# A change to a kernel

A Trainium2 kernel in raw Bass. Each change is traced through the code before it is run; then its result is given, and at the end why.

## The inputs

The reference program's inputs, by name, type and shape:

~~~text
x: float32 [64, 64, 128]
ctx_1024: float32 [64, 64, 128]
g_xattn: float32 [2]
g_ffn: float32 [2]
L0_xattn_Wq: float32 [128, 128]
L0_xattn_Wk: float32 [128, 128]
L0_xattn_Wv: float32 [128, 128]
L0_xattn_Wo: float32 [128, 128]
L0_ffn_ln1_w: float32 [2, 128]
L0_ffn_ln1_b: float32 [2, 128]
L0_ffn_ln2_w: float32 [2, 128]
L0_ffn_ln2_b: float32 [2, 128]
L0_ffn_wq: float32 [2, 128, 128]
L0_ffn_wk: float32 [2, 128, 128]
L0_ffn_wv: float32 [2, 128, 128]
L0_ffn_wo: float32 [2, 128, 128]
L0_ffn_bq: float32 [2, 128]
L0_ffn_bk: float32 [2, 128]
L0_ffn_bv: float32 [2, 128]
L0_ffn_bo: float32 [2, 128]
L0_ffn_gate_w: float32 [2, 128, 8]
L0_ffn_gate_b: float32 [2, 8]
L0_ffn_e_w1: float32 [2, 8, 128, 512]
L0_ffn_e_b1: float32 [2, 8, 512]
L0_ffn_e_w2: float32 [2, 8, 512, 128]
L0_ffn_e_b2: float32 [2, 8, 128]
L1_xattn_Wi_w: float32 [8, 384]
L1_xattn_Wi_b: float32 [8]
L1_xattn_Wf_w: float32 [8, 384]
L1_xattn_Wf_b: float32 [8]
L1_xattn_gn_w: float32 [128]
L1_xattn_gn_b: float32 [128]
L1_ffn_weight_int8: int8 [128, 128]
L1_ffn_weight_scale: float32 [128, 1]
L1_ffn_bias: float32 [128]
~~~

## The kernel

This version passes the check below. Parts that the changes do not touch are left out, as marked.

~~~python
from contextlib import ExitStack
import concourse.bass as bass
from concourse import mybir
P = 128
NSEQ, SEQ, D = 64, 64, 128
TOK = NSEQ * SEQ
NT = TOK // P
SPT = P // SEQ
HEADS, HD = 16, 8
MH, MHD = 8, 16
NE, DFF = 8, 512
CH = DFF // P
# ... lines 13 to 48 left out
HALF = NT // 2
DUPS = 4
TERMS = 3
ROW_M = SEQ
ROW_A = ROW_M + TERMS * SPT
ROWS_IN = 3 * P // 4
SPREADS = TERMS * (SPT + 1)
# ... lines 56 to 68 left out
def seen(eng, sem, value):
    if isinstance(value, int) and value <= 0:
        return
    eng.wait_ge(sem, value)
def capped(value, most):
    return min(value, most) if isinstance(value, int) else value
def arrived(t, par, each):
    return (t - par) * (each // 2) + each
def pipeline(eng, steps, n=NT, unroll=4):
# ... lines 78 to 85 left out
    with eng.Fori(head // unroll, n // unroll, 1) as turn:
# ... lines 87 to 106 left out
def chained(eng, segments, hooks=(), n=NT, unroll=4, opening=8):
# ... lines 108 to 120 left out
    def rolled(seg, begin, end):
        with eng.Fori(begin // unroll, end // unroll, 1) as turn:
# ... lines 123 to 141 left out
def build(nc, A, out):
    with ExitStack() as ctx:
# ... lines 144 to 159 left out
        V_END = VBUFS * SPT * HEADS * (HD + 1)
# ... lines 161 to 165 left out
        vst = shared[:, 0:V_END].rearrange("p (b s j g d) -> p b s j g d", b=VBUFS, s=SPT, g=2, d=HD + 1)
# ... lines 167 to 173 left out
        wg_raw = sb("wg_raw", [2 * MH, 3, D])
        wg_wide = sb("wg_wide", [P, 2, PAD + 2 * MH])
        wg_t = wg_wide[:, :, 0:2 * MH]
# ... lines 177 to 195 left out
        rhs_const = sb("rhs_const", [P, MH, SEQ], BF16)
# ... lines 197 to 200 left out
        before = sb("before", [NSEQ, NSEQ])
# ... lines 202 to 223 left out
        kts = sb("kts", [P, 2, SPT, SEQ])
        km = kbd[:, :, :, :].rearrange("p b a n -> p b (a n)").rearrange("p b (s h k) -> p b s h k", s=SPT, h=KM_HEADS)
        obias = sb("obias", [P, LAYERS, D])
        again = sb("again", [P, 2, P])
        v17 = sb("v17", [P, DUPS, MH * (MHD + 1) + VCOLS])
# ... lines 229 to 239 left out
        km16 = shared[:, K_END - 2 * 4 * P:K_END].rearrange("p (b s h k) -> p b s h k", b=2, s=SPT, h=4)
# ... lines 241 to 298 left out
        gates_i = sb("gates_i", [P, NT, MH])
        gates_f = sb("gates_f", [P, NT, MH])
        norm_col = sb("norm_col", [P, NT, MH])
        head_sum = sb("head_sum", [P, 2, MH])
        gtmp = oneh
        lsig = logits
        csum = sb("csum", [P, NT, MH])
        ctil = probs[:, :, 512:1024]
        rhs_all = w12[:, :].bitcast(BF16).rearrange("p (t n) -> p t n", t=NT)
        lhs_all = inner_all[:, 0:NT * P // 2].bitcast(BF16)
# ... lines 309 to 313 left out
        terms = spare[:, 1024:1024 + TERMS * 2 * P].bitcast(BF16).rearrange("p (g j b n) -> p g j b n", g=2, j=TERMS, b=2)
# ... lines 315 to 328 left out
        ps_xa = psum("ps_xa", 1024)
        ps_x, ps_a = ps_xa[:, 0:512], ps_xa[:, 512:1024]
        ps_v = psum("ps_v", 512)
        x_d = nc.dram_tensor("x_rows", (TOK, D), F32, kind="Internal").ap()
        y_d = nc.dram_tensor("y_rows", (YROWS, D), F32, kind="Internal").ap()
        am_d = nc.dram_tensor("am_rows", (2, P, TERMS, 2, SPT, SEQ), BF16, kind="Internal").ap()
        ps_s3 = ps_s[:, :].rearrange("p (r n) -> p r n", r=2)
        ps_xa3 = ps_xa[:, :].rearrange("p (r n) -> p r n", r=2)
        names = """weights_loaded b2b_loaded ffn_w_loaded pool_const setup_t setup_copied dve_setup
        bn_done stat_link vare_ready rstd_ready xn_ready xt_ready xts_ready ctx_used
        log_ready scores_begun proj_ready v_proj k_ready qk_ready kbd_ready vbd_ready scores_ready max_ready shifted_ready probs_ready
        pt_ready pts_ready yt_ready yts_ready o_ready recip_ready y_ready outp_ready x_updated bias_added
        pre_tr pre_sb logits_ps logits_sb pick_link gap_ready route_link route_exp mask_ready rank_ps slot_link onehots_ready apart_ready act_onehots turn_link inv_used rows_known slots_cast xa_stored turn_tr turn_x turn_w1 turn_w2 turn_hid turn_gelu turn_out turn_y xg0_loaded xg1_loaded xg2_loaded xg3_loaded y0_stored y1_stored y2_stored y3_stored hmean_ready seqlog_ready
        place_ps place_link tables_ready w1s_ready w2s_ready hs_ready quad_hid quad_gelu quad_out quad_added
        rows_ps rows_added
        xg_tr cg_tr xg_sb cg_sb gates_ps gates_sb gate_link gexp_ready gln_ready
        csum_ps gi_ready lsig_ready gate_step at_ps mt_ps nm_ready a_ready d_ready ctil_ready qcopy_ready col_ready sum_ready cent_ready sqsum_ready gained emd_ready
        vb16_ready gn_link square_ready gve_ready gstd_ready nbias_ready late_loaded x0_loaded x1_loaded x2_loaded x3_loaded inner_scaled inner_ready row_done stats_done first_done second_done biased fin_link qb_ready amax_ready amrow_ps
        scale_ps scale_ready q8_ready q8t_ps q8t_ready acc8_ready o1_ready o3_ready xb_ready xd_ready
        ctx0_loaded ctx1_loaded out_stored """
        S = {n: sem(n) for n in names.split()}
        ctx_loaded = [S["ctx0_loaded"], S["ctx1_loaded"]]
        x_loaded = [S["x0_loaded"], S["x1_loaded"], S["x2_loaded"], S["x3_loaded"]]
        xg_loaded = [S["xg0_loaded"], S["xg1_loaded"], S["xg2_loaded"], S["xg3_loaded"]]
        y_stored = [S["y0_stored"], S["y1_stored"], S["y2_stored"], S["y3_stored"]]
        fetched = [sem("fetched%d" % t) for t in range(RING)]
# ... lines 355 to 362 stand in the diff
        NORM1 = MLSTM + ACT_GROUPS * SUB
        FIRST, EARLY = NT // 4, 20
        CH_CROSS, CH_CROSS2, CH_EARLY, CH_LATE, CH_PRE0, CH_SELF1 = range(6)
        CH_PRE1, CH_M0, CH_M1, CH_N0, CH_N1 = (CH_SELF1 + NGROUP + k for k in range(5))
        AT_MEANS, AT_ROOT, AT_RSTD = NT - 2, NT - 1, NT
        AT_MEANS2, AT_ROOT2, AT_RSTD2 = NT + 7, NT + 8, NT + 9
        ATT = {"x": 0, 0: NT, 1: 2 * NT, "m": 3 * NT}
        TB = {"x": 0, 0: NT, 1: 2 * NT}
        UPD = {"x": 0, 0: NT, 1: 2 * NT, "m": 3 * NT}
        NCHUNK = 4
        CHUNK = NT // NCHUNK
        x_v = A["x"].rearrange("(t s) i d -> (s i) t d", s=SPT)
        ctx_v = A["ctx_1024"].rearrange("(t s) i d -> t (s i) d", s=SPT)
        out_v = out.rearrange("(u v s) i d -> u (s i) v d", v=QT, s=SPT)
        CONSTS = []
        block = ctx.enter_context(nc.Block())
        ROUTE_EXP = 12
        ROUTE_COUNTS = ROUTE_EXP + 3
        ROUTE_LINKS = ROUTE_COUNTS + 6
        STAT_LINKS = 6
        FIN = NCH
        XD = (NB - ACT_GROUPS) * SUB
        PICK_LINKS, SLOT_LINKS = 22, 16
        PLACE_TABLES = 14
        q8ps = [bank[:, :].bitcast(BF16)[:, 0:QW] for bank in (ps_x, ps_a)]
# ... lines 388 to 418 left out
                small_loads.append((wself[:, l, k, :], A["L0_ffn_" + name.lower()][l, :, :]))
        for l in range(LAYERS):
            small_loads.append((gatew[:, l, :], A["L0_ffn_gate_w"][l, :, :]))
        small_loads.append((wg_raw[0:MH, :, :], A["L1_xattn_Wi_w"].rearrange("h (k d) -> h k d", k=3)))
        small_loads.append((wg_raw[MH:2 * MH, :, :], A["L1_xattn_Wf_w"].rearrange("h (k d) -> h k d", k=3)))
        small_loads.append((w8[:, :], A["L1_ffn_weight_int8"]))
        small_loads.append((b2w[:, :], A["L0_ffn_e_b2"][1, :, :]))
        N_WLOADS = len(small_loads)
        LATE_EACH = -(-N_WLOADS // (2 * SUB - 2))
        @block.sync
        def _(sp):
            x3 = x_res[:, :].rearrange("p (t d) -> p t d", d=D)
            def x_load(q):
                a, b = q * (NT // 4), (q + 1) * (NT // 4)
                sp.dma_start(x3[:, a:b, :], x_v[:, a:b, :]).then_inc(x_loaded[q], 16)
            def late_loads(k):
                for dst, src in small_loads[k * LATE_EACH:(k + 1) * LATE_EACH]:
                    sp.dma_start(dst, src).then_inc(S["late_loaded"], 16)
            def ctx_load(base):
                def fn(t, par):
                    seen(sp, S["ctx_used"], base + t - 1)
                    sp.dma_start(ctx_in[:, par, :], ctx_v[bass.ds(t, 1), :, :].rearrange("a p d -> p (a d)")
                                 ).then_inc(ctx_loaded[par], 16)
                return fn
            def dup_load(t, par, slot):
# ... lines 444 to 464 stand in the diff
                sp.dma_start(w2[:, :, :, :], A["L0_ffn_e_w2"][l, :, :, :].rearrange("e (c p) d -> p e c d", p=P)
                             ).then_inc(S["ffn_w_loaded"], 16)
            first_ctx = ctx_load(0)
            x_load(0)
            first_ctx(0, 0)
            first_ctx(1, 1)
            for q in range(1, 4):
                x_load(q)
            for t in range(2, 2 * SUB):
                first_ctx(t, t % 2)
                late_loads(t - 2)
            sp.dma_start(b2b[:, :, :], A["L0_ffn_e_b2"][0:1, :, :].to_broadcast([P, NE, D])
                         ).then_inc(S["b2b_loaded"], 16)
            with sp.Fori(SUB, NT // 2, 1) as turn:
                for u in range(2):
                    first_ctx(turn * 2 + u, u)
            expert_load(0)
            sp.wait_ge(S["xn_ready"], PRE0 + NT)
            sp.dma_start(x_d.rearrange("(t p) d -> p t d", p=P), h_t.rearrange("p (t d) -> p t d", d=D)
                         ).then_inc(S["xa_stored"], 16)
            def turn_store(t, par, slot_):
                sp.wait_ge(S["turn_y"], t + 1)
                sp.dma_start(y_d[bass.ds(t * TURN, TURN), :], ty[:, slot_, :]).then_inc(y_stored[slot_], 16)
            pipeline(sp, [(0, turn_store, XBUFS)], NTURN)
            sp.wait_ge(S["second_done"], NT)
            for half in range(2):
                a, b = half * (NT // 2), (half + 1) * (NT // 2)
                sp.dma_start(ctx_rows[:, a * D:b * D].rearrange("p (a d) -> p a d", d=D),
                             ctx_v[a:b, :, :].rearrange("a p d -> p a d")).then_inc(ctx_loaded[half], 16)
            expert_load(1)
            sp.wait_ge(S["quad_out"], NQUAD)
            def fill_rhs(g):
                sp.dma_start(rhs_all[0:ROWS_IN, g * HALF:(g + 1) * HALF, :],
                             rhs_const[0:ROWS_IN, :, :].rearrange("p h n -> p (h n)").unsqueeze(1)
                             .to_broadcast([ROWS_IN, HALF, MH * SEQ])).then_inc(filled[g], 16)
            def fill_lhs(g):
                sp.dma_start(lhs_all[0:ROWS_IN, g * HALF * P:(g + 1) * HALF * P].rearrange("p (t c) -> p t c", c=P),
                             lhs_const[0:ROWS_IN, :].unsqueeze(1).to_broadcast([ROWS_IN, HALF, P])).then_inc(filled[g], 16)
            fill_rhs(0)
            for t in range(DUPS):
                dup_load(t, t % 2, t)
            sp.wait_ge(S["rows_ps"], NB)
# ... lines 507 to 514 stand in the diff
            def store(t, par):
                sp.wait_ge(S["o3_ready"], t + 1)
                sp.dma_start(out_v[bass.ds(t, 1), :, :, :].rearrange("a p v d -> p (a v) d"),
                             x_res[:, bass.ds(t * QW, QW)].rearrange("p (v d) -> p v d", v=QT)
                             ).then_inc(S["out_stored"], 16)
            pipeline(sp, [(0, store)], NT // QT)
            sp.wait_ge(S["out_stored"], 16 * (NT // QT))
        @block.gpsimd
        def _(pool):
            n = [0]
            def fresh(ins):
                n[0] += 1
                ins.then_inc(S["pool_const"], 1)
                pool.wait_ge(S["pool_const"], n[0])
            def select(ap, pattern, base, mult, cmp=ALU.is_ge, fill=0.0):
                fresh(pool.affine_select(out=ap, in_=ap, compare_op=cmp, fill=fill, base=base,
                                         pattern=pattern, channel_multiplier=mult))
            fresh(pool.memset(ident[:, :], 0.0))
            select(ident[:, :], [[-1, P]], 0, 1, ALU.not_equal, 1.0)
            fresh(pool.memset(ones_row[:, :], 1.0))
            fresh(pool.memset(wg_wide[:, :, :], 0.0))
            fresh(pool.memset(gate_wide[:, :], 0.0))
            CONSTS.append(n[0])
            def head_mask(buf, hh, hd, width, rows_):
                for part_no in range(P // rows_):
# ... lines 540 to 577 left out
            def other_constants():
# ... lines 579 to 583 left out
                for s_ in range(SPT):
# ... lines 585 to 587 left out
                for s_ in range(SPT):
                    part = lhs_const[:, s_ * SEQ:(s_ + 1) * SEQ]
                    select(part, [[-1, SEQ]], 0, 1, ALU.not_equal, 1.0)
                    for j in range(TERMS):
                        select(part, [[0, SEQ]], -(ROW_M + SPT * j + s_), 1, ALU.not_equal, -1.0)
                fresh(pool.memset(rhs_const[:, :, :], 0.0))
                select(rhs_const[:, :, :], [[0, MH], [1, SEQ]], 0, -1, ALU.is_ge, NEG)
                select(rhs_const[:, :, :], [[0, MH], [0, SEQ]], SEQ - 1, -1, ALU.is_ge, 0.0)
                for j in range(TERMS):
                    select(rhs_const[:, :, :], [[-1, MH], [0, SEQ]], -(ROW_A + MH * j), 1, ALU.not_equal, 1.0)
# ... lines 598 to 611 left out
            def kbd_step(base):
                def fn(t, par):
                    pool.wait_ge(S["qk_ready"], base + t + 1)
                    for g in range(SPT):
# ... lines 616 to 661 left out
            for b in range(XBUFS):
                pool.wait_ge(y_stored[b], 16 * len(range(b, NTURN, XBUFS)))
            straight([(LEAD, normalise), (AHEAD, kbd_after_scores), (0, fetch)])
            def second_weights(t, par):
                seen(pool, S["quad_out"], t - 1)
                e = pool.value_load(expert_of[0:1, bass.ds(t, 1)], min_val=0, max_val=NE - 1)
                pool.tensor_copy(w2s[:, par, :].unsqueeze(1), w2[:, bass.ds(e, 1), :, :].rearrange("p e c d -> p e (c d)")
                                 ).then_inc(S["w2s_ready"], 1)
            pool.wait_ge(S["ffn_w_loaded"], 16 * 4)
# ... lines 671 to 679 left out
            def operands(t, par, slot):
# ... lines 681 to 683 left out
                pool.tensor_tensor(km16[:, par, :, 2:4, :],
                                   h_t[:, bass.ds(t * P, P)].rearrange("p (s k) -> p s k", s=SPT).unsqueeze(2)
                                   .to_broadcast([P, SPT, 2, SEQ]),
                                   kmask4[:, 2:4, :].unsqueeze(1).to_broadcast([P, SPT, 2, SEQ]), ALU.mult)
                pool.tensor_copy(qts[:, par, :], ctx_t[:, bass.ds(t * P, P)]).then_inc(S["qcopy_ready"], 1)
                pool.tensor_copy(v17[:, slot, 0:MH * (MHD + 1)].rearrange("p (h d) -> p h d", h=MH)[:, :, 0:MHD], ctx_dup[:, slot, :].rearrange("p (h d) -> p h d", d=MHD)
# ... lines 690 to 699 left out
            for q in range(NCH):
                pool.wait_ge(S["nbias_ready"], 3 + NCHUNK)
                pool.wait_ge(S["xn_ready"], NORM1 + (q + 1) * CHT)
                pool.tensor_tensor(x3[:, q * CHT:(q + 1) * CHT, :], x3[:, q * CHT:(q + 1) * CHT, :],
                                   rowb[:, R_B1:R_B1 + D].unsqueeze(1).to_broadcast([P, CHT, D]), ALU.add
# ... lines 705 to 712 left out
        def _(act):
# ... lines 714 to 721 left out
            copied(rowb[:, 512:532], ps_v[:, 0:20])
# ... lines 723 to 733 left out
            def evac_t(base, l, vk, both):
                def fn(t, par):
# ... lines 736 to 739 left out
                    else:
                        i = nc.scalar.activation(xts[:, par, :], ps_x[:, 0:P], ACT.Identity,
                                                 bias=vec(vk + 1, l), scale=vec(vk, l))
                    i.then_inc(S["xts_ready"], 1)
                return fn
            def evac_qk(base, l):
                def fn(t, par):
                    act.wait_ge(S["proj_ready"], ATT[base] + t + 1)
                    if l is None and isinstance(t, int):
# ... lines 749 to 762 left out
            def evac_v(base):
                def fn(t, par, slot):
                    act.wait_ge(S["v_proj"], ATT[base] + t + 1)
                    for g in range(2):
                        h_ = slice(64 * g, 64 * g + 64)
                        i = nc.scalar.copy(vst[h_, slot, :, :, g, 0:HD],
                                           ps_x[h_, 2 * P:3 * P].rearrange("p (s j d) -> p s j d", s=SPT, d=HD))
                    i.then_inc(S["vbd_ready"], 1)
                return fn
            def exp_step(base):
                def fn(t, par):
                    act.wait_ge(S["shifted_ready"], ATT[base] + t + 1)
                    for half in range(2):
                        part = slice(512 * half, 512 * half + 512)
                        nc.scalar.activation(probs[:, par, part], shifted[:, par, part], ACT.Exp, scale=HD ** -0.5
                                             ).then_inc(S["probs_ready"], 1)
                return fn
            def evac_pt(base, half):
                def fn(t, par):
                    act.wait_ge(S["pt_ready"], 2 * ATT[base] + 2 * t + 1 + half)
                    nc.scalar.copy(probs_t[:, par, 512 * half:512 * half + 512], ps_v[:, :]).then_inc(S["pts_ready"], 1)
# ... lines 784 to 793 left out
            def pre_affine(g):
                act.wait_ge(S["pre_tr"], g + 1)
                seen(act, S["logits_ps"], g - 1)
                nc.scalar.activation(hx[:, g % 2, :], (ps_x, ps_a)[g % 2][:, :], ACT.Identity, bias=vec(3, 0),
                                     scale=vec(2, 0)).then_inc(S["pre_sb"], 1)
            def seq_affine(g):
                act.wait_ge(S["pre_tr"], NB + g + 1)
                nc.scalar.activation(h_t[:, g * BLK:(g + 1) * BLK], (ps_x, ps_a)[g % 2][:, :], ACT.Identity,
                                     bias=vec(3, 1), scale=vec(2, 1)).then_inc(S["pre_sb"], 1)
            def turn_affine(t, par):
                act.wait_ge(S["turn_tr"], t + 1)
                nc.scalar.activation(txs[:, par, :], (ps_x, ps_a)[par][:, 0:TURN], ACT.Identity, bias=vec(3, 0),
                                     scale=vec(2, 0)).then_inc(S["turn_x"], 1)
# ... lines 807 to 813 left out
            def inverse_root(dst, tmp, src, **scaled):
# ... lines 815 to 817 left out
                return nc.scalar.activation(dst, tmp, ACT.Exp, scale=-0.5)
# ... lines 819 to 824 left out
            def route_exp(l, nr, nt):
# ... lines 826 to 829 left out
                nc.scalar.activation(e21[0:nr, 0:nt], e21[0:nr, 0:nt], ACT.Exp).then_inc(S["route_exp"], 1)
# ... lines 831 to 838 left out
            def act_onehots(n):
# ... lines 840 to 845 left out
                for a, j in enumerate(cols):
                    t = q + STRIDE * j
                    nc.scalar.activation(apart[:, n % 2, a, :], turn_col[:, :], ACT.Abs, bias=slot_half[:, c, t:t + 1],
                                         scale=-1.0).then_inc(S["apart_ready"], 1)
                act.wait_ge(S["apart_ready"], ACT_COLS * (n + 1))
                for a, j in enumerate(cols):
                    t = q + STRIDE * j
                    i = nc.scalar.activation(onehot_a[:, n % 2, j, :], apart[:, n % 2, a, :], ACT.Relu,
                                             bias=row_no[:, t:t + 1], scale=minus_row[:, t:t + 1])
# ... lines 855 to 865 left out
            def context_copy(g):
                act.wait_ge(S["cg_tr"], g + 1)
                nc.scalar.copy(ctx_t[:, g * BLK:(g + 1) * BLK], (ps_v, ps_o)[g % 2][:, :]).then_inc(S["cg_sb"], 1)
# ... lines 869 to 877 left out
            def first_weights(t, par):
                seen(act, S["quad_hid"], t - 1)
                e = act.value_load(expert_of[0:1, bass.ds(t, 1)], min_val=0, max_val=NE - 1)
                nc.scalar.copy(w1s[:, par, :].unsqueeze(1), w1[:, bass.ds(e, 1), :])
# ... lines 882 to 891 left out
            act.wait_ge(S["ffn_w_loaded"], 16 * 4)
            act.wait_ge(S["tables_ready"], 1)
            pipeline(act, [(2, quad_gelu), (0, first_weights)], NQUAD, 2)
            nc.scalar.preload_act_table_set("natural_log_exp_and_others")
            def m_norm(g):
                for t in range(g * SUB, (g + 1) * SUB):
                    nc.scalar.activation(tile(work, t), tile(x_res, t), ACT.Identity, bias=nbias[:, t:t + 1],
                                         scale=rstd[:, t:t + 1]).then_inc(S["xn_ready"], 1)
            def x_copy(g):
                act.wait_ge(S["xg_tr"], g + 1)
                nc.scalar.copy(h_t[:, g * BLK:(g + 1) * BLK], (ps_x, ps_a)[g % 2][:, :]).then_inc(S["xg_sb"], 1)
            row_root(CH_M0, 0, NT // 2)
            act.wait_ge(S["nbias_ready"], 3)
            m_norm(0)
            m_norm(1)
            def softplus(g):
                part = gtmp[:, g * HALF:(g + 1) * HALF, :]
                act.wait_ge(S["gate_link"], g + 1)
                nc.scalar.activation(part, part, ACT.Exp).then_inc(S["gexp_ready"], 1)
                act.wait_ge(S["gexp_ready"], g + 1)
                nc.scalar.activation(part, part, ACT.Ln, bias=1.0).then_inc(S["gln_ready"], 1)
            x_copy(0)
            m_norm(2)
            row_root(CH_M1, NT // 2, NT)
            for g in range(1, NB - 2):
                x_copy(g)
            softplus(0)
# ... lines 919 to 924 stand in the diff
                    i = nc.scalar.activation(km16[:, par, :, h, :], h_t[:, bass.ds(t * P, P)].rearrange("p (s k) -> p s k", s=SPT),
# ... lines 926 to 940 stand in the diff
            def square(t, par):
                act.wait_ge(S["cent_ready"], t + 1)
                seen(act, S["sqsum_ready"], t - 1)
                nc.scalar.activation(squares[:, par, :], tile(h_t, t), ACT.Square).then_inc(S["square_ready"], 1)
            pipeline(act, [(4, copy_col), (1, decay_exp), (5, square), (0, queries)])
            act.wait_ge(S["gve_ready"], 1)
            inverse_root(gtmp[:, :, :], lsig[:, :, :], lsig[:, :, :], scale=1.0 / MHD).then_inc(S["gstd_ready"], 1)
            for q in range(NCHUNK):
                a, b = q * CHUNK, (q + 1) * CHUNK
                act.wait_ge(S["vare_ready"], CH_N0 - NGROUP + q + 1)
                inverse_root(rstd[:, a:b], logs[:, 0, a:b], aggr[:, a:b, 1], bias=eps_col[:, :]).then_inc(S["rstd_ready"], 1)
                act.wait_ge(S["nbias_ready"], 4 + q)
                for t in range(a, b):
                    nc.scalar.activation(tile(inner, t), tile(x_res, t), ACT.Identity, bias=nbias[:, t:t + 1],
                                         scale=rstd[:, t:t + 1]).then_inc(S["xn_ready"], 1)
            def unshift(t, par):
                act.wait_ge(S["qb_ready"], t + 1)
                seen(act, S["q8t_ps"], t - 1)
                nc.scalar.activation(q8[:, par, :], qb[:, par, :], ACT.Identity, bias=magic[:, :]
                                     ).then_inc(S["q8_ready"], 1)
            def evac_q8(t, par):
                act.wait_ge(S["q8t_ps"], t + 1)
                seen(act, S["acc8_ready"], t - 1)
                nc.scalar.copy(q8t[:, par, :], q8ps[par]).then_inc(S["q8t_ready"], 1)
            pipeline(act, [(3, evac_q8), (1, unshift)], NT // QT)
        @block.tensor
        def _(pe):
# ... lines 968 to 974 left out
            mm(ps_v[:, 0:20], ones_row[:, :], rows[:, 512:532]).then_inc(S["setup_t"], 1)
# ... lines 976 to 1007 left out
            def project(base, l):
                w = (lambda k: wx[:, k, :]) if l is None else (lambda k: wself[:, l, k, :])
                def fn(t, par):
                    pe.wait_ge(S["xts_ready"], TB[base] + t + 1)
                    if l is None and isinstance(t, int):
# ... lines 1013 to 1016 left out
            def project_v(base, l):
                w = (lambda k: wx[:, k, :]) if l is None else (lambda k: wself[:, l, k, :])
                def fn(t, par):
                    src = xts[:, par, :] if l is not None else cts[:, par, :]
                    wv = w(2).rearrange("p (j g d) -> p g j d", g=2, d=HD)
                    for s in range(SPT):
# ... lines 1023 to 1028 left out
            def scores(base, masked):
                def fn(t, par):
# ... lines 1031 to 1033 left out
                    for half in range(2 if masked else 0):
                        for s in range(SPT):
                            for r in range(ROWGROUPS):
                                rows_, c = slice(32 * r, 32 * r + 32), 32 + 32 * r - 32 * half
# ... lines 1038 to 1040 left out
                    for s in range(SPT):
                        for r in range(ROWGROUPS):
                            rows_ = slice(32 * r, 32 * r + 32)
# ... lines 1044 to 1047 left out
            def transpose_probs(base, half):
                def fn(t, par):
                    pe.wait_ge(S["probs_ready"], 2 * ATT[base] + 2 * t + 1 + half)
                    seen(pe, S["pts_ready"], 2 * ATT[base] + 2 * t + half)
                    for q in range(HEADS // 4):
                        j = HEADS // 4 * half + q
                        i = nc.tensor.transpose(ps_v[:, q * P:(q + 1) * P], probs[:, par, j * P:(j + 1) * P], ident[:, :])
                    i.then_inc(S["pt_ready"], 1)
                return fn
            def weigh(base):
                def fn(t, par, slot):
                    seen(pe, S["x_updated"], UPD[base] + t)
                    for j in range(HEADS // 2):
                        if j == HEADS // 4:
                            pe.wait_ge(S["pts_ready"], 2 * ATT[base] + 2 * t + 2)
                        for s in range(SPT):
# ... lines 1064 to 1100 left out
            def pre_logits(g):
                pe.wait_ge(S["pre_sb"], g + 1)
                for q in range(SUB):
                    t = (g * SUB + q) % HALF
                    i = mm((ps_o, ps_v)[2 * g // NB][:, t * NE:(t + 1) * NE + PAD], hx[:, g % 2, q * P:(q + 1) * P], gate_wide[:, :], False, True)
# ... lines 1106 to 1111 left out
            def invert(k):
                pe.wait_ge(S["onehots_ready"], k + 1)
                pe.wait_ge(S["act_onehots"], k + 1)
                for j in range(COLS):
                    i = mm(ps_v[:, 0:NTURN], onehot_b[:, k % 4, j, :], onehot_a[:, k % 2, j, :],
# ... lines 1117 to 1127 left out
            def turn_second(t, par, slot_):
                pe.wait_ge(S["turn_gelu"], t + 1)
                if isinstance(t, int):
                    pe.wait_ge(S["turn_w2"], t + 1)
                    seen(pe, S["turn_y"], t - 1)
                for c in range(CH):
                    i = mm((ps_o, ps_v)[par][:, 0:D], gels[:, par, c * TURN:(c + 1) * TURN],
# ... lines 1135 to 1138 left out
            wide = HALF + PAD // NE
            for bank in (ps_o, ps_v):
                mm(bank[:, 0:wide * NE].rearrange("p (t e) -> p t e", e=NE), ones_row[:, :],
                   rows[:, R_GB0:R_GB0 + NE].unsqueeze(1).to_broadcast([1, wide, NE]), True, False)
# ... lines 1143 to 1157 left out
            def context_group(g):
                pe.wait_ge(ctx_loaded[g // (NB // 2)], 8 * NT + 16)
                seen(pe, S["cg_sb"], g - 1)
                for q in range(SUB):
                    i = nc.tensor.transpose((ps_v, ps_o)[g % 2][:, q * P:(q + 1) * P], tile(ctx_rows, g * SUB + q), ident[:, :])
                i.then_inc(S["cg_tr"], 1)
            def gate_product(t, src, part):
                a = 512 * (t // HALF) + 16 * (t % HALF)
# ... lines 1166 to 1201 left out
            def quad_second(t, par):
# ... lines 1203 to 1205 left out
                for c in range(CH):
                    i = mm((ps_o, ps_v)[par][:, 0:QN], w2s[:, par, c * D:(c + 1) * D], gels[:, par, c * QN:(c + 1) * QN],
# ... lines 1208 to 1212 left out
            wide = HALF + PAD // 16
            for g in range(2):
                mm(ps_t[:, 512 * g:512 * g + wide * 16].rearrange("p (t n) -> p t n", n=16), ones_row[:, :],
                   rows[:, R_GI:R_GI + 16].unsqueeze(1).to_broadcast([1, wide, 16]), True, False)
# ... lines 1217 to 1241 left out
            def flat(a, g):
                return a[:, g * HALF:(g + 1) * HALF, :].rearrange("p t h -> p (t h)")
            def turn_inputs(g):
                pe.wait_ge(S["gi_ready"], g + 1)
                nc.tensor.transpose(ps_o[:, g * P:(g + 1) * P], flat(gates_i, g), ident[:, :]).then_inc(S["at_ps"], 1)
            def turn_forgets(g):
                pe.wait_ge(S["lsig_ready"], g + 1)
                nc.tensor.transpose(ps_v[:, g * P:(g + 1) * P], flat(lsig, g), ident[:, :]).then_inc(S["csum_ps"], 1)
            def turn_maxes(g):
                pe.wait_ge(S["nm_ready"], g + 1)
                nc.tensor.transpose(ps_v[:, (2 + g) * P:(3 + g) * P], nm_t[:, g, :], ident[:, :]).then_inc(S["mt_ps"], 1)
            for g in range(NB):
                if g == NB - 3:
                    turn_inputs(0)
                if g == NB - 2:
                    turn_forgets(0)
                i = x_gates(g)
                if g == NB // 2 - 1:
                    i.then_inc(S["gates_ps"], 1)
                if g + 2 < NB:
                    x_group(g + 2)
            i.then_inc(S["gates_ps"], 1)
            turn_inputs(1)
            turn_maxes(0)
            keep_streaming(12)
# ... lines 1267 to 1273 stand in the diff
            def scores16(t, par):
                pe.wait_ge(S["qcopy_ready"], t + 1)
                pe.wait_ge(S["kbd_ready"], ATT["m"] + t + 1)
                seen(pe, S["ctil_ready"], t - 1)
                pe.sem_inc(S["scores_begun"], 1)
                for s in range(SPT):
                    for r in range(2):
                        h_ = slice(64 * r, 64 * r + 64)
# ... lines 1282 to 1296 stand in the diff
                        a = h * (MHD + 1)
                        i = mm((ps_o, ps_v)[par][r, a:a + VCOLS], ctil[r, par, h * SEQ:(h + 1) * SEQ], v17[r, slot, a:a + VCOLS])
                i.then_inc(S["o_ready"], 1)
            pipeline(pe, [(3, weigh16, DUPS), (0, decay_step), (1, scores16)], unroll=8)
            pe.wait_ge(S["amax_ready"], 1)
            nc.tensor.transpose(ps_a[0:1, 0:P], amax[:, :], ident[:, :]).then_inc(S["amrow_ps"], 1)
            pe.wait_ge(S["scale_ready"], 1)
            mm(ps_v[:, 0:1], ones_row[:, :], am1[:, 0:1]).then_inc(S["scale_ps"], 1)
            def q8_transpose(t, par):
                pe.wait_ge(S["q8_ready"], t + 1)
                seen(pe, S["q8t_ready"], t - 1)
                for v in range(QT):
                    i = nc.tensor.transpose(q8ps[par][:, v * P:(v + 1) * P], q8[:, par, v * P:(v + 1) * P], identb[:, :])
                i.then_inc(S["q8t_ps"], 1)
            def q8_product(t, par):
                pe.wait_ge(S["q8t_ready"], t + 1)
                seen(pe, S["o1_ready"], t - 1)
                for v in range(QT):
                    i = mm((ps_o, ps_v)[par][:, v * D:(v + 1) * D], q8t[:, par, v * P:(v + 1) * P], w8t[:, :])
                i.then_inc(S["acc8_ready"], 1)
            pe.wait_ge(S["fin_link"], FIN + 3)
            pipeline(pe, [(4, q8_product), (2, q8_transpose)], NT // QT)
        @block.vector
        def _(dve):
            V = nc.vector
# ... lines 1322 to 1328 left out
            def row_means(k, need, a=0, b=NT, twice=False, done="bn_done"):
# ... lines 1330 to 1335 left out
                c = slice(a, b)
# ... lines 1337 to 1348 left out
            def row_rstd(k, a=0, b=NT, twice=False, bias=False):
                c = slice(a, b)
# ... lines 1351 to 1357 left out
            def quarter_bias(q):
                c = slice(q * CHUNK, (q + 1) * CHUNK)
# ... lines 1360 to 1362 left out
            def norm_step(src, base, tb, scale):
                def fn(t, par):
                    if isinstance(t, int):
                        seen(dve, S["xt_ready"], TB[tb] + t - 1)
                    V.tensor_scalar(xn[:, par, :], tile(src, t), mean[:, bass.ds(t, 1)], scale[:, bass.ds(t, 1)],
# ... lines 1368 to 1375 left out
            def shift_step(base):
                def fn(t, par):
                    dve.wait_ge(S["max_ready"], ATT[base] + t + 1)
                    V.tensor_tensor(shifted[:, par, :].rearrange("p (r h k) -> p r h k", r=ROWGROUPS, k=SEQ), ps_h4,
                                    rowmax[:, par, :].rearrange("p (r h) -> p r h", r=ROWGROUPS).unsqueeze(3)
# ... lines 1381 to 1383 left out
            def y_step(base):
                def fn(t, par):
                    dve.wait_ge(S["o_ready"], ATT[base] + t + 1)
                    o3_ = ps_o[:, 0:HEADS * (HD + 1)].rearrange("p (h d) -> p h d", h=HEADS)
                    V.reciprocal(recip[:, par, :].unsqueeze(2), o3_[:, :, HD:HD + 1]).then_inc(S["recip_ready"], 1)
                    dve.wait_ge(S["recip_ready"], ATT[base] + t + 1)
                    V.tensor_tensor(y[:, par, :].rearrange("p (h d) -> p h d", h=HEADS), o3_[:, :, 0:HD],
                                    recip[:, par, :].unsqueeze(2).to_broadcast([P, HEADS, HD]), ALU.mult
                                    ).then_inc(S["y_ready"], 1)
                return fn
            def add_step(base, dst, scale):
                def fn(t, par):
# ... lines 1396 to 1398 left out
                    V.scalar_tensor_tensor(tile(dst, t), ps_o[:, 3 * P:4 * P], scale, tile(dst, t), ALU.mult, ALU.add
                                           ).then_inc(S["x_updated"], 1)
                return fn
            def attention(base, src, dst, nbase, norm, scale):
                return [(L_OUT + 1, sums_step(dst, "x_updated", UPD[base])), (L_OUT, y_step(base)),
                        (L_SCORES, max_step(base)), (0, norm_step(src, nbase, base, norm)),
                        (L_OUT, add_step(base, dst, scale)), (L_SCORES, shift_step(base))]
            def first_choices():
# ... lines 1407 to 1411 left out
                for h in range(2):
                    t_ = slice(h * HALF, (h + 1) * HALF)
                    scored = (ps_o, ps_v)[h][:, 0:HALF * NE].rearrange("p (t e) -> p t e", e=NE)
                    def wide(v):
                        return v[:, t_].unsqueeze(2).to_broadcast([P, HALF, NE])
                    def first_best(best, hot, src):
                        link(V.tensor_reduce(best[:, t_], src, AXX, ALU.max))
                        link(V.tensor_tensor(hot[:, t_, :], src, wide(best), ALU.is_equal))
                        link(V.scalar_tensor_tensor(cand[:, t_, :], hot[:, t_, :], -float(NE), iota8[:, t_, :], ALU.mult, ALU.add))
                        link(V.tensor_reduce(first[:, t_], cand[:, t_, :], AXX, ALU.min))
                        link(V.tensor_tensor(hot[:, t_, :], cand[:, t_, :], wide(first), ALU.is_equal))
                    dve.wait_ge(S["logits_ps"], (h + 1) * NB // 2)
                    first_best(best1, cw, scored)
                    link(V.scalar_tensor_tensor(logits[:, t_, :], cw[:, t_, :], NEG, scored, ALU.mult, ALU.add))
                    first_best(best2, oneh, logits[:, t_, :])
                    V.tensor_tensor(mask[:, :, t_].rearrange("p e t -> p t e"), cw[:, t_, :], oneh[:, t_, :], ALU.add
# ... lines 1428 to 1441 left out
            def best_two():
# ... lines 1443 to 1447 left out
                r = slice(0, NSEQ)
                lg, c1, c2 = logits[r, 0:1, :], cw[r, 0:1, :], oneh[r, 0:1, :]
                def wide(v):
                    return v[r, 0:1].unsqueeze(2).to_broadcast([NSEQ, 1, NE])
# ... lines 1452 to 1463 left out
                link(V.tensor_tensor(counts[:, :].unsqueeze(1), c1, c2, ALU.add))
# ... lines 1465 to 1488 left out
            def find_slots():
# ... lines 1490 to 1503 left out
                link(V.scalar_tensor_tensor(pos, rank[:, :, :].rearrange("p e t -> p t e"), -1.0,
                                            slot_base[:, :].unsqueeze(1).to_broadcast([P, NT, NE]), ALU.add, ALU.add))
# ... lines 1506 to 1514 left out
                for n in range(PIECES):
                    c, q = divmod(n, STRIDE)
                    seen(dve, S["inv_used"], n - 1)
                    V.tensor_tensor(onehot_b[:, n % 4, :, :], col_no[:, :].unsqueeze(1).to_broadcast([P, COLS, P]),
                                    slot_row[:, c, q::STRIDE].unsqueeze(2).to_broadcast([P, COLS, P]), ALU.is_equal)
# ... lines 1520 to 1533 left out
                V.tensor_scalar(row_from[:, :], ps_v[:, 0:NTURN], float(HALF_ROW), None, ALU.add).then_inc(S["rows_known"], 1)
            def turn_weights(t, par, slot_):
                if isinstance(t, int):
# ... lines 1537 to 1540 left out
                V.tensor_copy(tb2s[:, slot_, :].unsqueeze(1), b2b[:, bass.ds(e, 1), :])
                V.tensor_copy(tw1s[:, par, :].unsqueeze(1), w1[:, bass.ds(e, 1), :]).then_inc(S["turn_w1"], 1)
                V.tensor_copy(tw2s[:, slot_, :].unsqueeze(1), w2[:, bass.ds(e, 1), :, :].rearrange("p e c d -> p e (c d)")
                              ).then_inc(S["turn_w2"], 1)
            def turn_bias(t, par, slot_):
                dve.wait_ge(S["turn_out"], t + 1)
                seen(dve, y_stored[slot_], (t - slot_) * (16 // XBUFS))
                V.tensor_tensor(ty[:, slot_, :], (ps_o, ps_v)[par][:, 0:D], tb2s[:, slot_, :], ALU.add
# ... lines 1549 to 1557 left out
            def x_sums(a, b):
                for q in range(4):
                    part = range(max(a, q * (NT // 4)), min(b, (q + 1) * (NT // 4)))
                    if part:
                        dve.wait_ge(x_loaded[q], 16)
# ... lines 1563 to 1599 left out
            dve.wait_ge(S["ffn_w_loaded"], 16 * 2)
            dve.wait_ge(S["b2b_loaded"], 16)
# ... lines 1602 to 1624 left out
            def make_tables():
# ... lines 1626 to 1640 left out
                link(V.tensor_tensor(chosen_place[:, :, :], chosen[:, :, :],
                                     place_base[:, :].unsqueeze(1).to_broadcast([NSEQ, 2, NE]), ALU.mult))
# ... lines 1643 to 1649 left out
                link(V.tensor_tensor(past[:, :, :], pair_no[:, :, :],
                                     upto_b[0:1, NE:2 * NE].unsqueeze(1).to_broadcast([1, NQUAD, NE]), ALU.is_ge))
# ... lines 1652 to 1654 left out
                def residual(q):
                    c = slice(q * quarter, (q + 1) * quarter)
# ... lines 1657 to 1669 left out
                link(V.tensor_copy(inner[:, :].rearrange("p (q i) -> p q i", i=SEQ),
                                   ps_x[:, 2 * PLACES:2 * PLACES + NSEQ].unsqueeze(2).to_broadcast([P, NSEQ, SEQ])))
                dve.wait_ge(S["tables_ready"], 1)
            make_tables()
            def add_quad(t, par):
# ... lines 1675 to 1678 left out
                for g in range(QUAD):
                    i = V.scalar_tensor_tensor(inner_all[:, bass.ds(q[g], SEQ)], (ps_o, ps_v)[par][:, g * SEQ:(g + 1) * SEQ],
# ... lines 1681 to 1685 left out
            def add_rows(b):
                dve.wait_ge(S["rows_ps"], b + 1)
                c = slice(b * BLK, (b + 1) * BLK)
# ... lines 1689 to 1698 left out
            def m_bias(g):
# ... lines 1700 to 1704 left out
                V.tensor_tensor(xg3, xg3, rowb[:, R_GNB:R_GNB + D].unsqueeze(1).to_broadcast([P, SUB, D]), ALU.add
# ... lines 1706 to 1725 left out
            def gate_step(i):
                steps[0] += 1
                i.then_inc(S["gate_step"], 1)
                dve.wait_ge(S["gate_step"], steps[0])
            def gates_in(g):
                t_ = slice(g * HALF, (g + 1) * HALF)
                dve.wait_ge(S["gates_ps"], g + 1)
                both = ps_t[:, 512 * g:512 * g + HALF * 16].rearrange("p (t k h) -> p t k h", k=2, h=MH)
                V.tensor_copy(gf[:, t_, :], both[:, :, 1, :]).then_inc(S["gates_sb"], 1)
                dve.wait_ge(S["gates_sb"], g + 1)
                V.scalar_tensor_tensor(gtmp[:, t_, :], gf[:, t_, :], -1.0, gf[:, t_, :], ALU.mult, ALU.min
                                       ).then_inc(S["gate_link"], 1)
                V.tensor_copy(gi[:, t_, :], both[:, :, 0, :]).then_inc(S["gi_ready"], 1)
            def log_gates(g):
                t_ = slice(g * HALF, (g + 1) * HALF)
                dve.wait_ge(S["gln_ready"], g + 1)
                V.scalar_tensor_tensor(lsig[:, t_, :], gf[:, t_, :], 0.0, gtmp[:, t_, :], ALU.min, ALU.subtract
                                       ).then_inc(S["lsig_ready"], 1)
            def running(g):
                dve.wait_ge(S["csum_ps"], g + 1)
                gate_step(V.tensor_tensor_scan(cs_t, again[:, 0, :], ps_v[:, g * P:(g + 1) * P], 0.0, ALU.mult, ALU.add))
                dve.wait_ge(S["at_ps"], g + 1)
                gate_step(V.tensor_tensor(am[:, 0, :], ps_o[:, g * P:(g + 1) * P], cs_t, ALU.subtract))
                gate_step(V.tensor_tensor_scan(am[:, 1, :], again[:, 1, :], am[:, 0, :], 0.0, ALU.add, ALU.max))
            def split_terms(g):
                value = am
                for j in range(TERMS):
                    gate_step(V.tensor_copy(terms[:, g, j, :, :], value))
                    if j < TERMS - 1:
                        gate_step(V.tensor_tensor(rest, value, terms[:, g, j, :, :], ALU.subtract))
# ... lines 1756 to 1782 left out
            def centre(t, par):
                dve.wait_ge(S["col_ready"], t + 1)
                o = (ps_o, ps_v)[par][:, 0:MH * (MHD + 1)].rearrange("p (h d) -> p h d", h=MH)
                V.tensor_reduce(head_sum[:, par, :], o[:, :, 0:MHD], AXX, ALU.add).then_inc(S["sum_ready"], 1)
                dve.wait_ge(S["sum_ready"], t + 1)
                V.scalar_tensor_tensor(tile(h_t, t).rearrange("p (h d) -> p h d", h=MH),
                                       head_sum[:, par, :].unsqueeze(2).to_broadcast([P, MH, MHD]), -1.0 / MHD,
                                       o[:, :, 0:MHD], ALU.mult, ALU.add).then_inc(S["cent_ready"], 1)
            def square_sum(t, par):
                dve.wait_ge(S["square_ready"], t + 1)
                V.tensor_reduce(lsig[:, bass.ds(t, 1), :].rearrange("p a h -> p (a h)"),
                                squares[:, par, :].rearrange("p (h d) -> p h d", h=MH), AXX, ALU.add
                                ).then_inc(S["sqsum_ready"], 1)
            pipeline(dve, [(2, ctil_step), (4, centre), (6, square_sum)])
            def head_norms():
# ... lines 1798 to 1808 left out
                dve.wait_ge(S["emd_ready"], 1)
                link(V.tensor_tensor(col, col, flat(csum), ALU.max))
# ... lines 1811 to 1817 left out
                def apply(q):
                    part = gtmp[:, q * CHUNK:(q + 1) * CHUNK, :].rearrange("p t h -> p (t h)")
                    y3 = h_t[:, q * w:(q + 1) * w].rearrange("p (n d) -> p n d", d=MHD)
                    link(V.tensor_tensor(y3, y3, part.unsqueeze(2).to_broadcast([P, CHUNK * MH, MHD]), ALU.mult))
# ... lines 1822 to 1856 left out
            V.reciprocal(xscale[:, 1:2], ps_v[:, 0:1]).then_inc(S["fin_link"], 1)
            V.tensor_copy(xscale[:, 0:1], ps_v[:, 0:1]).then_inc(S["fin_link"], 1)
# ... lines 1859 to 1863 left out
            def dequantise(t, par):
                dve.wait_ge(S["acc8_ready"], t + 1)
                seen(dve, S["o3_ready"], t - 1)
                V.scalar_tensor_tensor(o1[:, par, :].rearrange("p (v d) -> p v d", v=QT),
                                       (ps_o, ps_v)[par][:, 0:QW].rearrange("p (v d) -> p v d", v=QT), xscale[:, 0:1],
                                       rowb[:, R_WS:R_WS + D].unsqueeze(1).to_broadcast([P, QT, D]), ALU.mult, ALU.mult
# ... lines 1870 to 1894 left out
~~~

## The check

Each version is built for the chip and then run in the instruction-level simulator with its race detector on. The run must end, and the outputs must be finite and agree with the reference within bounds. A version can fail by a data race, a semaphore race, a deadlock, NaN or inf, wrong values, a read of memory that it has not written, or a refusal by the build. The simulator fills memory that was never written with NaN and refuses most reads of bytes that still belong to an earlier tile. The race detector takes semaphore waits and drains, with what follows from them, as order. Queue order serves between TensorE's matmuls and transposes, except in the row-tile case below; on another engine it does not order a compute instruction's write after an earlier compute instruction's read, whatever the distance. It also counts as data races, when nothing orders them, two engines on one PSUM bank and 32-partition quadrant, reads included; two matmuls from different row tiles of one tiling mode into one bank and quadrant; and two Pool instructions in which different Q7 cores both read or both write the same 16 partitions, the cores being counted from each operand's start partition. A wait on an engine's compute instruction covers its earlier compute instructions. Most reads of SBUF or PSUM bytes last written under another tensor's name are refused, padding included.

## Change 1, to the kernel above

~~~diff
--- before.py
+++ after.py
@@ -355,8 +355,18 @@
         dup_loaded, DUP0 = x_loaded, 16
         filled, FILL0 = ctx_loaded, 8 * NT + 16
         am_kept, am_spread = y_stored[1], y_stored[2:4]
+        term_kept, act_spread = x_loaded[0:TERMS], x_loaded[TERMS]
         STORED = [16 * len(range(b, NTURN, XBUFS)) for b in range(XBUFS)]
         GATE_STEPS = 3 + 2 * TERMS - 1
+        def spread_term(eng, g, j, landed):
+            t_ = slice(g * HALF, (g + 1) * HALF)
+            for k in range(SPT):
+                row = ROW_M + SPT * j + k
+                eng.dma_start(rhs_all[row:row + 1, t_, :].rearrange("o t (h n) -> o (t h) n", n=SEQ),
+                              am_d[g, :, j, 1, k, :].unsqueeze(0)).then_inc(landed, 16)
+            eng.dma_start(lhs_all[ROW_A + MH * j:ROW_A + MH * (j + 1), g * HALF * P:(g + 1) * HALF * P]
+                          .rearrange("h (t c) -> h t c", c=P),
+                          am_d[g, :, j, 0, :, :].rearrange("(t h) s n -> h t (s n)", h=MH)).then_inc(landed, 16)
         def SPLIT(g):
             return (g + 1) * GATE_STEPS
         CROSS, SELF0, PRE0, SELF1, PRE1, MLSTM = (k * NT for k in range(6))
@@ -444,21 +454,17 @@
                 seen(sp, S["vb16_ready"], t + 1 - DUPS)
                 sp.dma_start(ctx_dup[:, slot, :], ctx_v[bass.ds(t, 1), :, :].rearrange("a p d -> p (a d)")
                              ).then_inc(dup_loaded[slot], 16)
-            def spread(g):
+            def keep_terms(g):
+                for j in range(TERMS):
+                    sp.wait_ge(S["gate_step"], SPLIT(g) - 2 * (TERMS - 1 - j))
+                    sp.dma_start(am_d[g, :, j, :, :, :].rearrange("p b s n -> p (b s n)"),
+                                 terms[:, g, j, :, :].rearrange("p b n -> p (b n)")).then_inc(term_kept[j], 16)
+            def spread(g, n):
                 sp.wait_ge(filled[g], FILL0 + 32)
-                sp.wait_ge(S["gate_step"], SPLIT(g))
-                sp.dma_start(am_d[g, :, :, :, :, :].rearrange("p j b s n -> p (j b s n)"),
-                             terms[:, g, :, :, :].rearrange("p j b n -> p (j b n)")).then_inc(am_kept, 16)
-                sp.wait_ge(am_kept, STORED[1] + 16 * (g + 1))
-                t_ = slice(g * HALF, (g + 1) * HALF)
-                for j in range(TERMS):
-                    for k in range(SPT):
-                        row = ROW_M + SPT * j + k
-                        sp.dma_start(rhs_all[row:row + 1, t_, :].rearrange("o t (h n) -> o (t h) n", n=SEQ),
-                                     am_d[g, :, j, 1, k, :].unsqueeze(0)).then_inc(am_spread[g], 16)
-                    sp.dma_start(lhs_all[ROW_A + MH * j:ROW_A + MH * (j + 1), g * HALF * P:(g + 1) * HALF * P]
-                                 .rearrange("h (t c) -> h t c", c=P),
-                                 am_d[g, :, j, 0, :, :].rearrange("(t h) s n -> h t (s n)", h=MH)).then_inc(am_spread[g], 16)
+                keep_terms(g)
+                for j in range(n):
+                    sp.wait_ge(term_kept[j], 16 + 16 * (g + 1))
+                    spread_term(sp, g, j, am_spread[g])
             def expert_load(l):
                 sp.dma_start(w1[:, :, :], A["L0_ffn_e_w1"][l, :, :, :].rearrange("e d f -> d e f")
                              ).then_inc(S["ffn_w_loaded"], 16)
@@ -507,8 +513,8 @@
             fill_lhs(0)
             fill_lhs(1)
             fill_rhs(1)
-            spread(0)
-            spread(1)
+            spread(0, TERMS - 1)
+            spread(1, TERMS)
             with sp.Fori(1, NT // DUPS, 1) as turn:
                 for u in range(DUPS):
                     dup_load(turn * DUPS + u, u % 2, u)
@@ -919,6 +925,9 @@
             x_copy(NB - 2)
             x_copy(NB - 1)
             softplus(1)
+            act.wait_ge(filled[0], FILL0 + 32)
+            act.wait_ge(term_kept[TERMS - 1], 32)
+            spread_term(nc.scalar, 0, TERMS - 1, act_spread)
             def queries(t, par):
                 seen(act, S["scores_ready"], ATT["m"] + t - 1)
                 for h in range(2):
@@ -926,15 +935,15 @@
                                              ACT.Copy, scale=kmask4[:, h, 0:1])
                 i.then_inc(S["kbd_ready"], 1)
             def decay_exp(t, par):
-                if isinstance(t, int) and t == 1:
-                    act.wait_ge(S["mt_ps"], 2)
-                    nc.scalar.activation(csum[:, :, :].rearrange("p t h -> p (t h)"), ps_v[:, 2 * P:4 * P], ACT.Exp, scale=-1.0
-                                         ).then_inc(S["emd_ready"], 1)
                 act.wait_ge(S["a_ready"], t + 1)
                 seen(act, S["ctil_ready"], t - 1)
                 nc.scalar.activation(probs[:, par, 0:512], ps_t[:, par * 512:(par + 1) * 512], ACT.Exp).then_inc(S["d_ready"], 1)
             def copy_col(t, par):
                 act.wait_ge(S["o_ready"], ATT["m"] + t + 1)
+                if isinstance(t, int) and t == 1:
+                    act.wait_ge(S["mt_ps"], 2)
+                    nc.scalar.activation(csum[:, :, :].rearrange("p t h -> p (t h)"), ps_v[:, 2 * P:4 * P], ACT.Exp, scale=-1.0
+                                         ).then_inc(S["emd_ready"], 1)
                 o = (ps_o, ps_v)[par][:, 0:MH * (MHD + 1)].rearrange("p (h d) -> p h d", h=MH)
                 nc.scalar.copy(norm_col[:, bass.ds(t, 1), :].rearrange("p a h -> p (a h)").unsqueeze(2), o[:, :, MHD:MHD + 1]
                                ).then_inc(S["col_ready"], 1)
@@ -1267,7 +1276,9 @@
             turn_forgets(1)
             def decay_step(t, par):
                 if isinstance(t, int) and t in (0, 7):
-                    pe.wait_ge(am_spread[t // 7], STORED[2 + t // 7] + 16 * SPREADS)
+                    if t == 0:
+                        pe.wait_ge(act_spread, 16 + 16 * (SPT + 1))
+                    pe.wait_ge(am_spread[t // 7], STORED[2 + t // 7] + 16 * (SPREADS - (SPT + 1 if t == 0 else 0)))
                 seen(pe, S["d_ready"], t - 1)
                 mm(ps_t[:, par * 512:(par + 1) * 512], lhs_all[0:ROWS_IN, bass.ds(t * P, P)],
                    rhs_all[0:ROWS_IN, bass.ds(t, 1), :].rearrange("p a n -> p (a n)")).then_inc(S["a_ready"], 1)
@@ -1282,15 +1293,15 @@
                         i = mm((ps_s3, ps_xa3)[par][64 * s:64 * s + 64, r, 0:4 * SEQ], qts[h_, par, s * SEQ:(s + 1) * SEQ],
                                km16[h_, par, s, :, :].rearrange("p h k -> p (h k)"))
                 i.then_inc(S["scores_ready"], 1)
-                if isinstance(t, int) and t == 0:
-                    turn_maxes(1)
             def weigh16(t, par, slot):
-                if isinstance(t, int) and t == 1:
+                if isinstance(t, int) and t == 3:
                     pe.wait_ge(S["emd_ready"], 1)
                 pe.wait_ge(S["ctil_ready"], t + 1)
                 pe.wait_ge(S["vb16_ready"], t + 1)
                 seen(pe, S["cent_ready"], t - 1)
                 pe.sem_inc(S["scores_begun"], 1)
+                if isinstance(t, int) and t == 1:
+                    turn_maxes(1)
                 for h in range(MH):
                     for s in range(SPT):
                         r = slice(64 * s, 64 * s + 64)
~~~

### Trace

1. The diff, hunk by hunk.
 - Hunk 1 adds the names `term_kept = x_loaded[0:3]` and `act_spread = x_loaded[3]`. It adds `spread_term(eng, g, j, landed)`, with SPT + 1 = 3 DMAs per call: two rows of `rhs_all` and one block of `lhs_all`, all read from `am_d`.
 - Hunk 2 splits the store of `terms` to `am_d` into three stores, one per term j, counted on `term_kept[j]`. `spread(g, n)` spreads the first n terms.
 - Hunk 3 calls `spread(0, 2)` and `spread(1, 3)` on the sync queue.
 - Hunk 4 has ScalarE issue term 2 of half 0, after waits on `filled[0]` and `term_kept[2]`.
 - Hunk 5 moves the `emd_ready` activation (reads `ps_v[:, 256:512]`, writes `csum`) from `decay_exp(1)` to `copy_col(1)`.
 - Hunk 6 changes the waits of `decay_step(0)`: 16 + 48 on `act_spread`, and 48 fewer on `am_spread[0]`.
 - Hunk 7 moves `turn_maxes(1)` from after `scores16(0)` into `weigh16(1)`, and the `emd_ready` wait from `weigh16(1)` to `weigh16(3)`.

2. Store waits. `SPLIT(g) = (g+1)*GATE_STEPS`, with `GATE_STEPS = 3 + 6 - 1 = 8`. For g = 0 the waits are 8 - 4 = 4, 8 - 2 = 6 and 8. `running` makes steps 1 to 3, and `split_terms` makes copy 0 = 4, subtract = 5, copy 1 = 6, subtract = 7, copy 2 = 8. Each store follows its own copy. For g = 1 the values are 12, 14 and 16, which also match.

3. Shapes. `terms[:, g, j]` is [P, 2, 128], flattened to 256 per partition. `am_d[g, :, j]` is [P, 2, SPT, SEQ] = 256. The spread source `am_d[g, :, j, 1, k, :]` is 128 x 64 into one row of 16 tiles x 8 x 64 = 128 x 64. The spread DMAs have the removed code's shapes, and ScalarE may issue a plain DMA.

4. Counts on `am_spread`. `SPREADS = 3*3 = 9`. Half 0 now gets 2 terms x 3 = 6 DMAs = 96, and the wait asks `STORED[2] + 16*(9 - 3)` = STORED[2] + 96. Half 1 gets 9 DMAs and the wait asks STORED[3] + 144. Both agree.

5. Counts on `term_kept`. Question: what is the base of `x_loaded[j]` at `sp.wait_ge(term_kept[j], 16 + 16 * (g + 1))`? The 16 covers one `x_load(j)`. The first line of hunk 1, however, reads `dup_loaded, DUP0 = x_loaded, 16`, and `dup_load` ends in `.then_inc(dup_loaded[slot], 16)`. So `dup_loaded[0..3]` are the same four semaphores.

6. The increments in sync-queue order are these. `x_load(q)` gives each semaphore 16. `for t in range(DUPS): dup_load(t, t % 2, t)` runs before `spread(0, TERMS - 1)` and gives each 16 more, so 32. `keep_terms(0)` takes `term_kept[0..2]` to 48 and `keep_terms(1)` to 64. The loop `dup_load(turn * DUPS + u, ...)` then adds seven more per slot.

7. First trip, g = 0, j = 0. The wait is for 32. `x_load` plus `dup_load(0)` reach 32 without the term store. The wait can therefore be met without the term store. For g = 1 the wait is for 48, which 16 + 16 + the g = 0 store already meets.

8. Consequence for data. `spread_term(sp, 0, 0, ...)` may then read `am_d[0, :, 0]` while its store is in flight. The Trainium skill (DMA: Bandwidth & Descriptors) says that two DMAs through the same engine or queue are not ordered and that only the full completion count orders them, so being on one queue does not save this. For j = 1 the gap since the store is shorter still.

9. ScalarE's wait is `term_kept[TERMS - 1]` ≥ 32, on `x_loaded[2]`. `x_load(2)` and `dup_load(2)` reach 32 before term 2 is stored. ScalarE's other wait, `filled[0]`, says nothing about `gate_step` 8. Its DMA can therefore read `am_d[0, :, 2]` before the store is even issued, and that DRAM has no earlier writer in the printed code.

10. `act_spread` is `x_loaded[3]`. Its wait is 16 + 48 = 64, yet the contributors are x 16, dup 16 and the spread 48, which makes 80. Two of the three spread DMAs suffice, and later `dup_load(7)` also adds to it.

11. The consumer of `ctx_dup` counts the same semaphores. Its wait line is left out. With base `DUP0 = 16` and 16 per load, slot 0's second load would be awaited at 48, a value that the term store alone supplies. The exact line is unseen, so the verdict does not rest on it.

12. PSUM move, `turn_maxes(1)`. On PE it now precedes the matmuls of `weigh16(1)`, also into `ps_v`. It is a full-height transpose followed by 64-row tiles, which are not row tiles of one mode, so queue order serves. Its own `nm_ready` wait moves with it.

13. Does the `emd_ready` activation meet PE on `ps_v`? In `copy_col(1)` it runs after `o_ready` for t = 1. `weigh16(2)` writes `ps_o`, and `weigh16(3)` waits for `emd_ready`. `centre(1)` on DVE waits for `col_ready`, whose copy follows the activation on ScalarE. The bank is closed on both sides.

14. Do the maxes survive `weigh16(1)`? It writes columns up to 119 + VCOLS of `ps_v`, and the activation reads from 256, so VCOLS must be at most 137. That constant is left out, and the point stays open.

15. Cycle check. `copy_col(1)` is at ScalarE turn 5 and needs PE turn 4. `weigh16(3)` is at PE turn 6 and needs ScalarE turn 5. Earlier ScalarE work in turns 0 to 4 needs only PE turns up to 4, so no cycle appears.

16. Weighing. The reuse of `x_loaded` for term stores and ScalarE's spread, while `dup_load` still counts on it, is wrong on every schedule. The 32 in both first waits is reachable by `x_load` and `dup_load`, without the term store. The wait itself is met before the spread's read, so a semaphore race is the expected first report. The data race on `am_d` (or a read of unwritten DRAM) is next, with steps 10 and 14 behind it.

Verdict before the run: it fails with a semaphore race (chance of passing: 4 in 100).

### Result

The version produced NaN or inf.

~~~text
NonfiniteError: am_rows has 8192 nan elements, 100%
~~~

## Trying a fix

Steps 7 to 9 found it: the 8192 NaN elements in `am_rows` are one 128 x 64 row source, read before its store. The message does not fix which engine read first. `dup_load` shares `x_loaded`, so the repair moves these counts, with step 10's, to finished `y_stored` semaphores.

~~~diff
--- before.py
+++ after.py
@@ -356,5 +356,5 @@
         filled, FILL0 = ctx_loaded, 8 * NT + 16
         am_kept, am_spread = y_stored[1], y_stored[2:4]
-        term_kept, act_spread = x_loaded[0:TERMS], x_loaded[TERMS]
+        act_spread = y_stored[0]
         STORED = [16 * len(range(b, NTURN, XBUFS)) for b in range(XBUFS)]
         GATE_STEPS = 3 + 2 * TERMS - 1
@@ -459,10 +459,10 @@
                     sp.wait_ge(S["gate_step"], SPLIT(g) - 2 * (TERMS - 1 - j))
                     sp.dma_start(am_d[g, :, j, :, :, :].rearrange("p b s n -> p (b s n)"),
-                                 terms[:, g, j, :, :].rearrange("p b n -> p (b n)")).then_inc(term_kept[j], 16)
+                                 terms[:, g, j, :, :].rearrange("p b n -> p (b n)")).then_inc(am_kept, 16)
+                    sp.wait_ge(am_kept, STORED[1] + 16 * (TERMS * g + j + 1))
             def spread(g, n):
                 sp.wait_ge(filled[g], FILL0 + 32)
                 keep_terms(g)
                 for j in range(n):
-                    sp.wait_ge(term_kept[j], 16 + 16 * (g + 1))
                     spread_term(sp, g, j, am_spread[g])
             def expert_load(l):
@@ -927,5 +927,5 @@
             softplus(1)
             act.wait_ge(filled[0], FILL0 + 32)
-            act.wait_ge(term_kept[TERMS - 1], 32)
+            act.wait_ge(am_kept, STORED[1] + 16 * TERMS)
             spread_term(nc.scalar, 0, TERMS - 1, act_spread)
             def queries(t, par):
@@ -1278,5 +1278,5 @@
                 if isinstance(t, int) and t in (0, 7):
                     if t == 0:
-                        pe.wait_ge(act_spread, 16 + 16 * (SPT + 1))
+                        pe.wait_ge(act_spread, STORED[0] + 16 * (SPT + 1))
                     pe.wait_ge(am_spread[t // 7], STORED[2 + t // 7] + 16 * (SPREADS - (SPT + 1 if t == 0 else 0)))
                 seen(pe, S["d_ready"], t - 1)
~~~

Each term store is awaited on `am_kept` before the next is issued, so no later increment can stand in for an earlier one. ScalarE waits for 48 above `STORED[1]`, and half 1 adds only after those 48. TensorE asks all 48 on `y_stored[0]`. Remaining risks are an unseen later use of `y_stored[0]` and the moved `turn_maxes(1)`, with `VCOLS` left out. Both seem smaller than the fault removed. Chance of passing: 80 in 100.

The patched version passed the check.

The run confirms that the waits, now on `y_stored` counts, suffice for the check; the patched version was not run on a chip. The patch cures the fault but adds more order than needed. Each term store must land before the next is issued, and the first spread of a half waits for all three, so their overlap is given up. No run tested the `act_spread` change or the moved `turn_maxes(1)` alone.

## Why change 1 failed

A wait for a count orders a read after a store only if the count cannot be reached without that store. The Trainium skill (DMA: Bandwidth & Descriptors) rests this on the full completion count of the earlier DMA. Before the change, `am_kept` was `y_stored[1]`. Its earlier increments were complete and counted in `STORED[1]`, so 16 more could come only from the store. The change moved the waits to `x_loaded`, where `x_load` and `dup_load` alone reach the 32 that each first wait asks, so a spread could read `am_d` before its term had landed. A chip could be harmed (not run): the wait can be met by unrelated DMAs, so stale DRAM could be spread.

The trace in hindsight. Step 16 went wrong. Step 9 had already found one read that gives this message: ScalarE "can therefore read `am_d[0, :, 2]` before the store is even issued", from DRAM with "no earlier writer". Step 16 then ranked a semaphore race first because "the wait itself is met before the spread's read". It named "a read of unwritten DRAM" only as a later report, and never said that such a read returns NaN. The stated rule that memory never written holds NaN made NaN the forecast to prefer.

Step 8's remark that for j = 1 the gap is "shorter still" is unsupported: the three j = 0 spread DMAs stand between. The counts of steps 6, 7 and 10 hold. Step 10's threshold of 64, where 80 is reached, is absent from the patched version, which asks for `STORED[0]` + 48. Step 14's open point did no harm in the run: the moved `turn_maxes(1)` and exponential remain.

To carry over. When a change reuses a semaphore through an alias, add up, for each new wait, every increment under all its names that can land before it. If unrelated DMAs alone meet the wait on the first write of a float DRAM buffer, and the read can come before the store is even issued, follow the read to the unwritten bytes and forecast NaN.
